# A change to a kernel

A Trainium2 kernel in raw Bass. Each change is traced through the code before it is run; then its result is given, and at the end why.

## The inputs

The reference program's inputs, by name, type and shape:

~~~text
x: float32 [16, 512, 256]
ctx_1024: float32 [16, 64, 256]
mask_SxS2_bk1: bool [512, 64]
L0_xattn_Wq: float32 [256, 256]
L0_xattn_Wk: float32 [256, 256]
L0_xattn_Wv: float32 [256, 256]
L0_xattn_wq_h: float32 [256, 16]
L0_xattn_bq_h: float32 [16]
L0_xattn_wk_h: float32 [256, 16]
L0_xattn_bk_h: float32 [16]
L0_xattn_wv_h: float32 [256, 16]
L0_xattn_bv_h: float32 [16]
L0_xattn_Wo: float32 [256, 256]
L0_ffn_w1: float32 [1024, 256]
L0_ffn_b1: float32 [1024]
L0_ffn_w2: float32 [256, 1024]
L0_ffn_b2: float32 [256]
~~~

## The kernel

This version passes the check below. Parts that the changes do not touch are left out, as marked.

~~~python
from contextlib import ExitStack
import concourse.bass as bass
from concourse import mybir
ALU = mybir.AluOpType
ACT = mybir.ActivationFunctionType
AX = mybir.AxisListType
F32 = mybir.dt.float32
F16 = mybir.dt.float16
BF16 = mybir.dt.bfloat16
U32 = mybir.dt.uint32
U8 = mybir.dt.uint8
P = 128
EPS = 1e-5
MASKED = -1000000000.0
X_SCALE = 2048.0
H_TOP = 2.0 ** 14
E_SCALE = 2.0 ** 15
MV_TOP = 2.0 ** 10
LEAST_BOUND = 1e-20
def xattn_ffn_kernel(nc, x, ctx_in, mask, Wq, Wk, Wv, wq_h, bq_h, wk_h, bk_h, wv_h, bv_h, Wo,
                     w1, b1, w2, b2, out):
    B, S, D = x.shape
    SK = ctx_in.shape[1]
    HD = wq_h.shape[1]
    H = w1.shape[0]
    T = S // P
    KD = D // P
    C = H // P
    KT = B * SK // P
    HALF = 512
    NH = B * SK // HALF
    SCORE_SCALE = float(HD) ** -0.5
    V_AT = 32
    POOL_HI = (1, 5, 6, 7)
    ACT_HI = (0, 2, 3, 4)
    TAIL = 2
    assert S == 512 and D == 256 and SK == 64 and HD == 16 and C == 8 and B % 2 == 0 and NH == 2
    x_v = x.rearrange("b (p j) d -> b p j d", p=P)
    out_v = out.rearrange("b (p j) d -> b p j d", p=P)
    with ExitStack() as stack:
        def sb(name, shape, dt=F32):
            return stack.enter_context(nc.sbuf_tensor(name, shape, dt))
        def sem(name):
            return stack.enter_context(nc.semaphore(name))
        ident = sb("ident", [P, P])
        ident16 = sb("ident16", [P, P], F16)
        ones = sb("ones", [P, P])
        sel = sb("sel", [P, V_AT + HD])
        wq_sb = sb("wq_sb", [P, KD, D])
        wk_sb = sb("wk_sb", [P, KD, D])
        wv_sb = sb("wv_sb", [P, KD, D])
        wo_sb = sb("wo_sb", [P, KD, D])
        wqT = sb("wqT", [P, KD, D])
        wkT = sb("wkT", [P, KD, D])
        wvT = sb("wvT", [P, KD, D])
# ... lines 56 to 78 left out
        neg1 = sb("neg1", [P, C * D], F16)
        neg2 = sb("neg2", [P, KD * H], F16)
        sgn1 = sb("sgn1", [P, C * D], F16)
# ... lines 82 to 94 left out
        inv_pow2 = sb("inv_pow2", [P, 1])
        h_scale = sb("h_scale", [P, 1])
        h_unscale = sb("h_unscale", [P, 1])
        abs2 = sb("abs2", [P, KD])
# ... lines 99 to 111 left out
        st = [sb(f"st{n}", [P, T, 2]) for n in range(2)]
        nmean = [sb(f"nmean{n}", [P, T]) for n in range(2)]
        vare = [sb(f"vare{n}", [P, T]) for n in range(2)]
        rstd = [sb(f"rstd{n}", [P, T]) for n in range(2)]
        nmr = [sb(f"nmr{n}", [P, T]) for n in range(2)]
        xh = [sb(f"xh{n}", [P, T, D]) for n in range(2)]
        xT_hi = sb("xT_hi", [P, KD, S], F16)
        xT_lo = sb("xT_lo", [P, KD, S], F16)
        sc = sb("sc", [P, T, SK])
        nmax = sb("nmax", [P, T])
        e_sb = sb("e_sb", [P, T, SK])
        e_hl = sb("e_hl", [P, T, 2, SK], F16)
        esum = sb("esum", [P, T])
        esum_scaled = sb("esum_scaled", [P, T])
        einv = sb("einv", [P, T])
        eT = sb("eT", [P, T, P], F16)
        x1 = sb("x1", [P, T, D])
        x1b = [sb(f"x1b{n}", [P, T, D]) for n in range(2)]
        x_hi = [sb(f"x_hi{n}", [P, KD, S], F16) for n in range(2)]
        x_lo = [sb(f"x_lo{n}", [P, KD, S], F16) for n in range(2)]
        h_sb = [sb(f"h_sb{n}", [P, S]) for n in range(4)]
        h_hi = [sb(f"h_hi{n}", [P, S], F16) for n in range(4)]
        h_lo = [sb(f"h_lo{n}", [P, S], F16) for n in range(4)]
        z_sb = [sb(f"z_sb{n}", [P, T, D]) for n in range(2)]
        psY = [stack.enter_context(nc.psum_tensor(f"psY{n}", [P, 512], F32)) for n in range(4)]
        psZ = [stack.enter_context(nc.psum_tensor(f"psZ{n}", [P, 512], F32)) for n in range(2)]
        psW = [stack.enter_context(nc.psum_tensor(f"psW{n}", [P, 512], F32)) for n in range(2)]
        loaded = {n: sem("ld_" + n) for n in
                  ("wq", "wk", "wv", "wo", "kq_heads", "v_head", "biases", "ctx", "mask", "w1", "w2", "b1", "b2")}
        consts = sem("consts")
        identity = sem("identity")
        gaps_zeroed = sem("gaps_zeroed")
        sel_ready = sem("sel_ready")
        bq_ready = sem("bq_ready")
        bias_abs_ready = sem("bias_abs_ready")
        kv_maxed = sem("kv_maxed")
        mags_ready = sem("mags_ready")
        mags_reduced = sem("mags_reduced")
        mv_steps = sem("mv_steps")
        mv_scales_ready = sem("mv_scales_ready")
        M_hi_copied = sem("M_hi_copied")
# ... lines 153 to 179 left out
        sgn1_ready = sem("sgn1_ready")
# ... lines 181 to 186 left out
        alpha1_ready = sem("alpha1_ready")
        scales_ready = sem("scales_ready")
        diag2_ready = sem("diag2_ready")
        alpha2_ready = sem("alpha2_ready")
# ... lines 191 to 196 left out
        x_turned = sem("x_turned")
        xT_hi_copied = sem("xT_hi_copied")
        xT_copied = sem("xT_copied")
        scored = sem("scored")
        sc_steps = sem("sc_steps")
        sc_maxed = sem("sc_maxed")
        exped = sem("exped")
        e_hi_done = sem("e_hi_done")
        e_split = sem("e_split")
        esum_used = sem("esum_used")
        einv_ready = sem("einv_ready")
        e_turned = sem("e_turned")
        eT_copied = sem("eT_copied")
        attended = sem("attended")
        x1_ready = sem("x1_ready")
        x1_turned = sem("x1_turned")
        hi_copied = sem("hi_copied")
        lo_copied = sem("lo_copied")
        y_ready = sem("y_ready")
        gelu_done = sem("gelu_done")
        hi_by_act = sem("hi_by_act")
        hi_by_pool = sem("hi_by_pool")
        h_lo_done = sem("h_lo_done")
        z_added = sem("z_added")
        z_scaled = sem("z_scaled")
        x1b_ready = sem("x1b_ready")
        out_ready = sem("out_ready")
        out_half_ready = sem("out_half_ready")
        wait_carrier = sem("wait_carrier")
        block = stack.enter_context(nc.Block())
        def val(i, par, per, n):
            return i * (2 * per) + (per * par + n)
        def dma_val(i, par):
            return i * 16 + 16 * (par // 2 + 1)
        def wait(eng, s, v):
            if not isinstance(v, int) or v > 0:
                eng.wait_ge(s, v)
        def wait_apart(eng, s, v):
            if not isinstance(v, int) or v > 0:
                eng.wait_ge(s, v)
                eng.sem_inc(wait_carrier, 1)
        def V_bank(n):
            return (psY + psZ + psZ)[n]
        def is_body(i, par, b):
            return isinstance(i, int) and 2 * i + par == b
        def has(i, par):
            return not isinstance(i, int) or 0 <= 2 * i + par < B
        def pipeline(eng, body, ahead=2):
            pairs = (B - ahead) // 2
            for b in range(-1, 2):
                body(b // 2, b % 2)
            with eng.Fori(1, pairs) as i:
                body(i, 0)
                body(i, 1)
            for b in range(2 * pairs, B + 1):
                body(b // 2, b % 2)
        @block.sync
        def _(sp):
            def rows(w):
                return w.rearrange("(k p) n -> p k n", p=P)
            def load_x(i, par):
                sp.dma_start(x_in[par % 2][:, :, :], x_v[i * 2 + par, :, :, :]) \
                  .then_inc(x_loaded[par % 2], 16)
# ... lines 260 to 274 left out
            def body(i, par):
                if has(i, par + 3):
                    wait(sp, x1_ready, val(i, par + 1, 1, 1))
                    load_x(i, par + 3)
                if is_body(i, par, B):
                    for n in range(2):
                        sp.wait_ge((out_ready, out_half_ready)[n], (B, 1)[n])
                        sp.dma_start(out_v[B - 1, :, 2 * n:2 * n + 2, :],
                                     z_sb[(B - 1) % 2][:, 2 * n:2 * n + 2, :]) \
                          .then_inc(out_stored[(B - 1) % 2], 16)
                elif has(i, par - 1):
                    wait(sp, out_ready, val(i, par - 1, 1, 1))
                    sp.dma_start(out_v[i * 2 + (par - 1), :, :, :], z_sb[(par - 1) % 2][:, :, :]) \
                      .then_inc(out_stored[(par - 1) % 2], 16)
            pipeline(sp, body, ahead=3)
            for n, s in enumerate(out_stored):
                sp.wait_ge(s, 16 * (B // 2 + n))
        @block.gpsimd
        def _(pool):
            nc.gpsimd.memset(ident[:, :], 0.0).then_inc(consts, 1)
            nc.gpsimd.memset(ident16[:, :], 0.0).then_inc(consts, 1)
            nc.gpsimd.memset(ones[:, :], 1.0).then_inc(consts, 1)
            nc.gpsimd.memset(mhalf[:, :], -0.5).then_inc(consts, 1)
            nc.gpsimd.memset(masked_sb[:, :, :], MASKED).then_inc(consts, 1)
            pool.wait_ge(consts, 2)
            for m in (ident, ident16):
                nc.gpsimd.affine_select(out=m[:, :], in_=m[:, :], compare_op=ALU.not_equal,
                                        fill=1.0, base=0, pattern=[[-1, P]],
                                        channel_multiplier=1).then_inc(identity, 1)
            pool.wait_ge(consts, 5)
            pool.wait_ge(identity, 2)
            nc.gpsimd.memset(wkvh[:, :, :], 0.0).then_inc(gaps_zeroed, 1)
            nc.gpsimd.memset(sel[:, :], 0.0).then_inc(gaps_zeroed, 1)
            nc.gpsimd.memset(mags[:, :], 0.0).then_inc(gaps_zeroed, 1)
            pool.wait_ge(gaps_zeroed, 3)
            def norm(i, par, n, src):
                wait_apart(pool, stats[n], val(i, par, 1, 1))
                nc.gpsimd.tensor_scalar(vare[n][:, :], st[n][:, :, 1], 1.0, EPS, ALU.mult, ALU.add) \
                    .then_inc(norm_steps[n], 1)
                nc.gpsimd.tensor_scalar(nmean[n][:, :], st[n][:, :, 0], -1.0, 1.0, ALU.mult,
                                        ALU.mult).then_inc(norm_steps[n], 1)
                wait(pool, norm_steps[n], val(i, par, 4, 2))
                nc.gpsimd.tensor_tensor(rstd[n][:, :], vare[n][:, :], mhalf[:, :], ALU.pow) \
                    .then_inc(norm_steps[n], 1)
                wait(pool, norm_steps[n], val(i, par, 4, 3))
                nc.gpsimd.tensor_tensor(nmr[n][:, :], nmean[n][:, :], rstd[n][:, :], ALU.mult) \
                    .then_inc(norm_steps[n], 1)
                wait(pool, (x_turned, x1_turned)[n], val(i, par - 1, KD, KD))
                wait_apart(pool, norm_steps[n], val(i, par, 4, 4))
                for j in range(T):
                    last = nc.gpsimd.tensor_scalar(xh[n][:, j, :], src[:, j, :],
                                                   rstd[n][:, j:j + 1], nmr[n][:, j:j + 1],
                                                   ALU.mult, ALU.add)
                last.then_inc(normed[n], 1)
            def top_of_hidden():
                pool.wait_ge(top_ready, 1)
                nc.gpsimd.partition_all_reduce(top_all[:, :], top[:, :], P,
                                               bass.bass_isa.ReduceOp.max).then_inc(top_reduced, 1)
            def hi(i, par, c):
                wait(pool, z_added, val(i, par, C, c - 3))
                wait_apart(pool, gelu_done, val(i, par, C, c + 1))
                nc.gpsimd.tensor_scalar(h_hi[c % 4][:, :], h_sb[c % 4][:, :], h_scale[:, :], 1.0,
                                        ALU.mult, ALU.mult).then_inc(hi_by_pool, 1)
            def body(i, par):
                if is_body(i, par, 0):
                    pool.wait_ge(scales_ready, 1)
                if has(i, par + 2) and not is_body(i, par, -1):
                    norm(i, par + 2, 0, x_in[par % 2])
                if has(i, par):
                    hi(i, par, 1)
                if has(i, par + 1):
                    norm(i, par + 1, 1, x1)
                if has(i, par):
                    hi(i, par, 5)
                    hi(i, par, 6)
                    hi(i, par, 7)
                if has(i, par - 1):
                    n = (par - 1) % 2
                    tiles = slice(0, 2) if is_body(i, par, B) else slice(0, T)
                    wait(pool, z_scaled, val(i, par - 1, 2, 1 if is_body(i, par, B) else 2))
                    wait(pool, x1b_ready, val(i, par - 1, 1, 1))
                    nc.gpsimd.tensor_tensor(z_sb[n][:, tiles, :], z_sb[n][:, tiles, :],
                                            x1b[n][:, tiles, :], ALU.add).then_inc(out_ready, 1)
                if has(i, par + 1):
                    n = (par + 1) % 2
                    wait(pool, x1_ready, val(i, par + 1, 1, 1))
                    wait(pool, out_ready, val(i, par - 1, 1, 1))
                    nc.gpsimd.tensor_tensor(x1b[n][:, :, :], x1[:, :, :],
                                            b2_bc[:, :].unsqueeze(1).to_broadcast([P, T, D]),
                                            ALU.add).then_inc(x1b_ready, 1)
            norm(0, 0, 0, x_in[0])
            pool.wait_ge(mags_ready, 4)
            nc.gpsimd.partition_all_reduce(mags_all[:, :], mags[:, :], P,
                                           bass.bass_isa.ReduceOp.max).then_inc(mags_reduced, 1)
            pool.wait_ge(mags_reduced, 1)
            norm(0, 1, 0, x_in[1])
            top_of_hidden()
            pool.wait_ge(loaded["b2"], 16)
            pipeline(pool, body)
        @block.scalar
        def _(act):
# ... lines 376 to 380 left out
            def copy_V(n):
                act.wait_ge(pe_V, n + 1)
                nc.scalar.activation(V_hl[:, 2 * n:2 * n + 2, 0, :],
                                     V_bank(n)[:, :].rearrange("p (b d) -> p b d", b=2),
                                     ACT.Copy, scale=mv_scale[:, 1:2]).then_inc(V_hi_copied, 1)
            def exp(i, par):
                wait(act, sc_maxed, val(i, par, 1, 1))
                wait(act, e_split, val(i, par - 1, 1, 1))
                wait(act, esum_used, val(i, par - 1, 1, 1))
                for j in range(T):
                    last = nc.scalar.activation(e_sb[:, j, :], sc[:, j, :], ACT.Exp,
                                                bias=nmax[:, j:j + 1], scale=1.0,
                                                accum_out=esum[:, j:j + 1])
                last.then_inc(exped, 1)
                wait(act, exped, val(i, par, 1, 1))
                wait(act, e_turned, val(i, par - 1, 1, 1))
                nc.scalar.activation(e_hl[:, :, 0, :], e_sb[:, :, :], ACT.Copy,
                                     scale=E_SCALE).then_inc(e_hi_done, 1)
            def gelu(i, par, c):
                wait(act, y_ready, val(i, par, C, c + 1))
                wait(act, h_lo_done, val(i, par, C, c - 3))
                nc.scalar.activation(h_sb[c % 4][:, :], psY[c % 4][:, :], ACT.Gelu,
                                     bias=b1_col[:, c:c + 1], scale=alpha1x[:, c:c + 1]) \
                    .then_inc(gelu_done, 1)
            def hi(i, par, c):
                wait(act, gelu_done, val(i, par, C, c + 1))
                wait(act, z_added, val(i, par, C, c - 3))
                nc.scalar.activation(h_hi[c % 4][:, :], h_sb[c % 4][:, :], ACT.Copy,
                                     scale=h_scale[:, :]).then_inc(hi_by_act, 1)
            def copy_xT(i, par):
                wait(act, scored, val(i, par - 1, 1, 1))
                for k in range(KD):
                    wait(act, x_turned, val(i, par, KD, k + 1))
                    nc.scalar.activation(xT_hi[:, k, :], psW[k][:, :], ACT.Copy,
                                         scale=X_SCALE).then_inc(xT_hi_copied, 1)
            act.wait_ge(pe_wT, 3)
            nc.scalar.activation(wvT[:, :, :].rearrange("p k n -> p (k n)"), psY[2][:, :],
                                 ACT.Copy).then_inc(wvT_copied, 1)
            def copy_values(n):
                act.wait_ge(khT_copied, n + 1)
                for h in range(2):
                    nc.scalar.activation(vhT[V_AT:, n * (B // 2):(n + 1) * (B // 2), h, :],
                                         psY[n][V_AT:V_AT + HD, :].rearrange("p (b t) -> p b t", t=SK),
                                         ACT.Identity, bias=bv_col[V_AT:, :], scale=1.0) \
                        .then_inc(vhT_copied, 1)
            def copy_M(n):
                for k in range(KD):
                    m = n * KD + k
                    act.wait_ge(pe_M, m + 1)
                    nc.scalar.activation(M_hl[:, k, n * (B // 2):(n + 1) * (B // 2), 0, :],
                                         (psY[2], psY[3], psZ[0], psZ[1])[m][:, :]
                                         .rearrange("p (b t) -> p b t", t=SK),
                                         ACT.Copy, scale=mv_scale[:, 0:1]).then_inc(M_hi_copied, 1)
            def copy_c(n):
                act.wait_ge(pe_c, n + 1)
                nc.scalar.activation(c_sb[:, n * HALF:(n + 1) * HALF], psY[n][:, :],
                                     ACT.Copy).then_inc(c_copied, 1)
            copy_values(0)
            copy_xT(0, 0)
# ... lines 440 to 452 left out
            def row_sums_2():
                act.wait_ge(loaded["w2"], 16)
                act.wait_ge(magnitudes1, 1)
                for k in range(KD):
                    last = nc.scalar.activation(magnitudes[:, k * H:(k + 1) * H], w2_sb[:, k, :], ACT.Abs,
                                                accum_out=abs2[:, k:k + 1])
                last.then_inc(magnitudes2, 1)
            def body(i, par):
                late, early, ffn = (has(i, par + d) for d in (1, 2, 0))
                if late:
                    wait(act, e_turned, val(i, par + 1, 1, 1))
                    wait(act, attended, val(i, par, 2, 2))
                    nc.scalar.activation(eT[:, :, :].rearrange("p j t -> p (j t)"),
                                         psW[0][:, :].bitcast(F16)[:, 0:T * P], ACT.Copy) \
                        .then_inc(eT_copied, 1)
                if is_body(i, par, -1):
                    copy_V(1)
                    row_sums_2()
                    copy_V(2)
                if is_body(i, par, 0):
                    act.wait_ge(alpha1_ready, 1)
                    act.wait_ge(b1_copied, 1)
                    act.wait_ge(scales_ready, 1)
                if ffn:
                    gelu(i, par, 0)
                    hi(i, par, 0)
                    gelu(i, par, 1)
                    gelu(i, par, 2)
                    gelu(i, par, 3)
                for b in range(2):
                    if is_body(i, par, b):
                        copy_V(4 + 2 * b)
                        copy_V(5 + 2 * b)
                if early:
                    copy_xT(i, par + 2)
                if is_body(i, par, -1):
                    copy_V(3)
                if ffn:
                    gelu(i, par, 4)
                    hi(i, par, 2)
                    hi(i, par, 3)
                    gelu(i, par, 5)
                    hi(i, par, 4)
                    gelu(i, par, 6)
                    gelu(i, par, 7)
                if late:
                    n = (par + 1) % 2
                    wait(act, y_ready, val(i, par - 1, C, C))
                    for m, k in enumerate(reversed(range(KD))):
                        wait(act, x1_turned, val(i, par + 1, KD, m + 1))
                        nc.scalar.activation(x_hi[n][:, k, :], psW[k][:, :], ACT.Copy,
                                             scale=X_SCALE).then_inc(hi_copied, 1)
                if is_body(i, par, -1):
                    act.wait_ge(pe_sgn, KD)
                    nc.scalar.activation(sgn1T[:, 1, :], psZ[1][:, :].bitcast(F16),
                                         ACT.Copy).then_inc(sgn1T_copied[1], 1)
                if early:
                    exp(i, par + 2)
            pipeline(act, body)
        @block.vector
        def _(dve):
            def raw_bn(n, src):
                for j in range(T):
                    last = nc.vector.bn_stats(st_raw[n][:, j, :], src[:, j, :])
                return last
            def bn(i, par, n):
                wait(dve, normed[n], val(i, par - 1, 1, 1))
                wait_apart(dve, raw_stats[n], val(i, par, 1, 1))
                for j in range(T):
                    last = nc.vector.bn_aggr(st[n][:, j, :], st_raw[n][:, j, :])
                last.then_inc(stats[n], 1)
            def lo(i, par, c):
                owner, chunks = (hi_by_act, ACT_HI) if c in ACT_HI else (hi_by_pool, POOL_HI)
                wait(dve, owner, val(i, par, len(chunks), chunks.index(c) + 1))
                nc.vector.scalar_tensor_tensor(out=h_lo[c % 4][:, :], in0=h_sb[c % 4][:, :],
                                               scalar=h_scale[:, :], in1=h_hi[c % 4][:, :],
                                               op0=ALU.mult, op1=ALU.subtract).then_inc(h_lo_done, 1)
            def scores(i, par):
                wait(dve, scored, val(i, par, 1, 1))
                wait(dve, exped, val(i, par - 1, 1, 1))
                b0 = i * (2 * SK) + par * SK
                ps = psW[0][:, :].rearrange("p (j n t) -> p j n t", j=T, n=2)
                nc.vector.scalar_tensor_tensor(
                    out=sc[:, :, :], in0=ps[:, :, 0, :], scalar=score_unscale[:, :],
                    in1=c_sb[:, bass.ds(b0, SK)].unsqueeze(1).to_broadcast([P, T, SK]),
                    op0=ALU.mult, op1=ALU.add).then_inc(sc_steps, 1)
                wait(dve, sc_steps, val(i, par, 3, 1))
                nc.vector.scalar_tensor_tensor(
                    out=sc[:, :, :], in0=ps[:, :, 1, :], scalar=score_unscale[:, :],
                    in1=sc[:, :, :], op0=ALU.mult, op1=ALU.add).then_inc(sc_steps, 1)
            def mask_and_max(i, par):
                wait_apart(dve, sc_steps, val(i, par, 3, 2))
                nc.vector.copy_predicated(sc[:, :, :], mask_sb[:, :, :], masked_sb[:, :, :]) \
                    .then_inc(sc_steps, 1)
                wait(dve, sc_steps, val(i, par, 3, 3))
                nc.vector.tensor_reduce(nmax[:, :], sc[:, :, :], AX.X, ALU.max, negate=True) \
                    .then_inc(sc_maxed, 1)
            def first_norm(i, par):
                n = par % 2
                wait(dve, x_loaded[n], dma_val(i, par))
                raw_bn(0, x_in[n]).then_inc(raw_stats[0], 1)
                bn(i, par, 0)
# ... lines 555 to 568 left out
            def minus_where_negative(neg, w_flat):
                nc.vector.tensor_scalar(neg[:, :], w_flat, 0.0, None, ALU.is_lt).then_inc(sgn_steps, 1)
            def signs(sgn, neg, w_flat, step, ready):
                dve.wait_ge(sgn_steps, step)
                nc.vector.scalar_tensor_tensor(out=sgn[:, :], in0=w_flat, scalar=0.0, in1=neg[:, :],
                                               op0=ALU.is_gt, op1=ALU.subtract).then_inc(ready, 1)
            def split_xT(i, par):
                for k in range(KD):
                    wait(dve, xT_hi_copied, val(i, par, KD, k + 1))
                    nc.vector.scalar_tensor_tensor(out=xT_lo[:, k, :], in0=psW[k][:, :], scalar=X_SCALE,
                                                   in1=xT_hi[:, k, :], op0=ALU.mult,
                                                   op1=ALU.subtract).then_inc(xT_copied, 1)
            def copy_V(n):
                dve.wait_ge(V_hi_copied, n + 1)
                nc.vector.scalar_tensor_tensor(
                    out=V_hl[:, 2 * n:2 * n + 2, 1, :],
                    in0=V_bank(n)[:, :].rearrange("p (b d) -> p b d", b=2),
                    scalar=mv_scale[:, 1:2], in1=V_hl[:, 2 * n:2 * n + 2, 0, :],
                    op0=ALU.mult, op1=ALU.subtract).then_inc(V_copied, 1)
# ... lines 588 to 593 left out
            for n, w in enumerate((wkT, wqT)):
                dve.wait_ge(pe_wT, n + 1)
                nc.vector.tensor_copy(w[:, :, :].rearrange("p k n -> p (k n)"), psY[n][:, :]) \
                    .then_inc(wT_copied, 1)
            dve.wait_ge(pe_kq_heads, 1)
            nc.vector.tensor_copy(wkvh[:, :, 0:HD], psY[3][:, D:D + KD * HD]
                                  .rearrange("p (k h) -> p k h", k=KD)).then_inc(kq_heads_copied, 1)
            nc.vector.tensor_copy(wqhT[:, :], psY[3][0:HD, 0:D]).then_inc(kq_heads_copied, 1)
            for k in range(KD):
                for n in range(NH):
# ... lines 604 to 616 left out
            dve.wait_ge(pe_v_head, 1)
            nc.vector.tensor_copy(wkvh[:, :, V_AT:], psY[1][:, 0:KD * HD]
                                  .rearrange("p (k h) -> p k h", k=KD)).then_inc(v_head_copied, 1)
            dve.wait_ge(pe_wo_b1, 1)
# ... lines 621 to 629 left out
            def largest_kv(n):
                dve.wait_ge(pe_kv, n + 1)
                nc.vector.tensor_reduce(kv_max[:, n:n + 1], psY[n][0:V_AT + HD, :], AX.X, ALU.max,
                                        apply_absolute_value=True).then_inc(kv_maxed, 1)
            def copy_keys(n):
                nc.vector.tensor_scalar(khT[:, n * HALF:(n + 1) * HALF], psY[n][0:HD, :],
                                        bk_col[:, :], SCORE_SCALE, ALU.add, ALU.mult) \
                    .then_inc(khT_copied, 1)
# ... lines 638 to 644 left out
            dve.wait_ge(bias_abs_ready, 2)
            for col, scale in ((0, SCORE_SCALE), (1, 1.0)):
                rows = slice(col * V_AT, col * V_AT + HD)
                nc.vector.tensor_scalar(mags[rows, col:col + 1], kv_max[rows, NH:], bias_abs[rows, :],
                                        scale, ALU.add, ALU.mult).then_inc(mags_ready, 1)
            copy_keys(1)
            dve.wait_ge(mags_reduced, 1)
# ... lines 652 to 668 left out
            for m, (k, n) in enumerate((k, n) for n in range(NH) for k in range(KD)):
                dve.wait_ge(M_hi_copied, m + 1)
                part = M_hl[:, k, n * (B // 2):(n + 1) * (B // 2), :, :]
                nc.vector.scalar_tensor_tensor(
                    out=part[:, :, 1, :], in0=(psY[2], psY[3], psZ[0], psZ[1])[m][:, :]
                    .rearrange("p (b t) -> p b t", t=SK), scalar=mv_scale[:, 0:1],
                    in1=part[:, :, 0, :], op0=ALU.mult, op1=ALU.subtract).then_inc(M_copied, 1)
# ... lines 676 to 680 left out
            def hidden_scales():
# ... lines 682 to 691 left out
                dve.wait_ge(scale_steps, 6)
                nc.vector.tensor_scalar(h_scale[:, :], inv_pow2[:, :], H_TOP, None,
                                        ALU.mult).then_inc(scales_ready, 1)
            def diagonals():
                dve.wait_ge(magnitudes2, 1)
                for k in range(KD):
                    nc.vector.tensor_scalar(diag2[:, k, :], ident[:, :], abs2[:, k:k + 1], 1.0 / H,
                                            ALU.mult, ALU.mult).then_inc(diag2_ready, 1)
            def copy_signs_2():
                for n in range(2):
                    dve.wait_ge(pe_sgn, KD + n + 1)
                    nc.vector.tensor_copy(sgn2T[:, 4 * n:4 * n + 4, :].rearrange("p c d -> p (c d)"),
                                          psZ[n][:, :].bitcast(F16)).then_inc(sgn2T_copied, 1)
            def scale_alpha2():
                dve.wait_ge(scales_ready, 1)
                dve.wait_ge(pe_alpha2, 1)
                nc.vector.tensor_scalar(alpha2_bc[:, :], psZ[0][:, 0:D], h_unscale[:, :], None,
                                        ALU.mult).then_inc(alpha2_ready, 1)
            def body(i, par):
                late, early, ffn, prev = (has(i, par + d) for d in (1, 2, 0, -1))
                if prev:
                    lo(i, par - 1, 6)
                    lo(i, par - 1, 7)
                if late:
                    wait(dve, exped, val(i, par + 1, 1, 1))
# ... lines 717 to 736 left out
                if prev:
                    m = (par - 1) % 2
                    wait(dve, z_added, val(i, par - 1, C, C))
                    if is_body(i, par, 1):
                        dve.wait_ge(alpha2_ready, 1)
# ... lines 742 to 750 left out
                    dve.wait_ge(z_scaled, 2 * B)
                    dve.wait_ge(x1b_ready, B)
                    nc.vector.tensor_tensor(z_sb[m][:, 2:4, :], z_sb[m][:, 2:4, :], x1b[m][:, 2:4, :],
                                            ALU.add).then_inc(out_half_ready, 1)
                if late:
                    m = (par + 1) % 2
                    wait(dve, einv_ready, val(i, par + 1, 1, 1))
                    wait(dve, x1b_ready, val(i, par, 1, 1))
                    for j in range(T):
                        if j % 2 == 0:
                            wait(dve, attended, val(i, par + 1, 2, j // 2 + 1))
                        last = nc.vector.scalar_tensor_tensor(
                            out=x1[:, j, :], in0=psW[j // 2][:, (j % 2) * D:(j % 2 + 1) * D],
                            scalar=einv[:, j:j + 1], in1=x_in[m][:, j, :], op0=ALU.mult, op1=ALU.add)
                    last.then_inc(x1_ready, 1)
                    wait(dve, x1_ready, val(i, par + 1, 1, 1))
                    raw_bn(1, x1).then_inc(raw_stats[1], 1)
                    bn(i, par + 1, 1)
                if ffn:
                    lo(i, par, 0)
                for b in range(2):
                    if is_body(i, par, b):
                        copy_V(4 + 2 * b)
                        copy_V(5 + 2 * b)
                if early:
                    split_xT(i, par + 2)
                if is_body(i, par, 0):
                    copy_signs_2()
                if is_body(i, par, -1):
                    signs(sgn1, neg1, w1_flat, 1, sgn1_ready)
                if ffn:
                    lo(i, par, 1)
                    lo(i, par, 2)
                    lo(i, par, 3)
                if early:
                    scores(i, par + 2)
                if ffn:
                    lo(i, par, 4)
                if early:
                    mask_and_max(i, par + 2)
                if is_body(i, par, -1):
                    copy_V(2)
                    dve.wait_ge(pe_sgn, 1)
                    nc.vector.tensor_copy(sgn1T[:, 0, :], psZ[0][:, :].bitcast(F16)) \
                        .then_inc(sgn1T_copied[0], 1)
                if ffn:
                    lo(i, par, 5)
                if late:
                    m = (par + 1) % 2
                    for n, k in enumerate(reversed(range(KD))):
                        wait(dve, hi_copied, val(i, par + 1, KD, n + 1))
                        nc.vector.scalar_tensor_tensor(out=x_lo[m][:, k, :], in0=psW[k][:, :],
                                                       scalar=X_SCALE, in1=x_hi[m][:, k, :],
                                                       op0=ALU.mult, op1=ALU.subtract) \
                            .then_inc(lo_copied, 1)
# ... lines 806 to 810 left out
        def _(pe):
            def turn_square(n, w, name):
                pe.wait_ge(loaded[name], 16)
                for k in range(KD):
                    for m in range(KD):
                        last = nc.tensor.transpose(psY[n][:, k * D + m * P:k * D + (m + 1) * P],
                                                   w[:, m, k * P:(k + 1) * P], ident[:, :])
                last.then_inc(pe_wT, 1)
            def turn_context():
                pe.wait_ge(loaded["ctx"], 16)
                for k in range(KD):
                    for h in range(NH):
                        ps = (psZ[0], psZ[1], psW[0], psW[1])[k * NH + h]
                        for t in range(HALF // P):
                            last = nc.tensor.transpose(ps[:, t * P:(t + 1) * P],
                                                       ctx_sb[:, h * (HALF // P) + t, k * P:(k + 1) * P],
                                                       ident[:, :])
                        last.then_inc(pe_ctxT, 1)
            def key_and_query_heads():
                pe.wait_ge(loaded["kq_heads"], 32)
                pe.wait_ge(wT_copied, 1)
                for m in range(KD):
                    at = D + m * HD
                    for k in range(KD):
                        nc.tensor.matmul(psY[3][:, at:at + HD], wkT[:, k, m * P:(m + 1) * P],
                                         kh_sb[:, k, :], start=(k == 0), stop=(k == KD - 1))
                pe.wait_ge(wT_copied, 2)
                for k in range(KD):
                    last = nc.tensor.matmul(psY[3][0:HD, 0:D], qh_sb[:, k, :], wqT[:, k, :],
                                            start=(k == 0), stop=(k == KD - 1))
                last.then_inc(pe_kq_heads, 1)
            def value_head():
                pe.wait_ge(loaded["v_head"], 16)
                pe.wait_ge(wvT_copied, 1)
                for m in range(KD):
                    for k in range(KD):
                        last = nc.tensor.matmul(psY[1][:, m * HD:(m + 1) * HD], wvT[:, k, m * P:(m + 1) * P],
                                                vh_sb[:, k, :], start=(k == 0), stop=(k == KD - 1))
                last.then_inc(pe_v_head, 1)
            def wo_blocks_and_b1():
                pe.wait_ge(sel_ready, 1)
                pe.wait_ge(loaded["wo"], 16)
                pe.wait_ge(loaded["b1"], 16)
                pe.wait_ge(ctxT_copied, 3)
                for k in range(KD):
                    nc.tensor.matmul(psW[0][0:V_AT + HD, 0:D], sel[:, :], wo_sb[:, k, :],
                                     start=(k == 0), stop=(k == KD - 1))
                nc.tensor.transpose(psW[0][:, D:D + C], b1_row[:, :], ident[0:C, 0:C]).then_inc(pe_wo_b1, 1)
            def keys_and_values():
                pe.wait_ge(kq_heads_copied, 2)
                pe.wait_ge(v_head_copied, 1)
                pe.wait_ge(ctxT_copied, 4)
                for n in range(NH):
                    for k in range(KD):
                        last = nc.tensor.matmul(psY[n][0:V_AT + HD, :], wkvh[:, k, :],
                                                ctxT[:, k, n * HALF:(n + 1) * HALF],
                                                start=(k == 0), stop=(k == KD - 1))
                    last.then_inc(pe_kv, 1)
            def score_weights(n):
                pe.wait_ge(khT_copied, n + 1)
                for k in range(KD):
                    nc.tensor.matmul((psY[2], psY[3], psZ[0], psZ[1])[n * KD + k][:, :],
                                     wqhT[:, k * P:(k + 1) * P], khT[:, n * HALF:(n + 1) * HALF],
                                     start=True, stop=True).then_inc(pe_M, 1)
            def score_constants(n):
                pe.wait_ge(bq_ready, 1)
                pe.wait_ge(vhT_copied, 2 * n + 2)
                nc.tensor.matmul(psY[n][:, :], bq_rep[:, :], khT[:, n * HALF:(n + 1) * HALF],
                                 start=True, stop=True).then_inc(pe_c, 1)
            def values(n):
# ... lines 881 to 887 left out
                elif n < 6:
                    pe.wait_ge(sgn1T_copied[n - 4], 1)
                    pe.wait_ge(alpha2_ready, 1)
                else:
                    pe.wait_ge(z_scaled, 2)
                for m in range(2):
# ... lines 894 to 897 left out
            def turn_signs_1():
                pe.wait_ge(sgn1_ready, 1)
                pe.wait_ge(M_copied, 4)
                for k in range(KD):
                    ps = psZ[k][:, :].bitcast(F16)
                    for c in range(C):
                        last = nc.tensor.transpose(ps[:, c * P:(c + 1) * P],
                                                   sgn1[:, c * D + k * P:c * D + (k + 1) * P], ident16[:, :])
                    last.then_inc(pe_sgn, 1)
            def turn_signs_2():
                pe.wait_ge(sgn2_ready, 1)
                pe.wait_ge(V_copied, 6)
                for n in range(2):
                    ps = psZ[n][:, :].bitcast(F16)
                    for c in range(4):
                        for k in range(KD):
                            a = k * H + (4 * n + c) * P
                            last = nc.tensor.transpose(ps[:, c * D + k * P:c * D + (k + 1) * P],
                                                       sgn2[:, a:a + P], ident16[:, :])
                    last.then_inc(pe_sgn, 1)
            def sum_alpha2():
                pe.wait_ge(diag2_ready, 2)
                pe.wait_ge(sgn1T_copied[0], 1)
                for k in range(KD):
                    last = nc.tensor.matmul(psZ[0][:, k * P:(k + 1) * P], ones[:, :], diag2[:, k, :],
                                            start=True, stop=True)
                last.then_inc(pe_alpha2, 1)
            def turn_x(i, par, n):
                wait(pe, normed[n], val(i, par, 1, 1))
                if n == 0:
                    wait(pe, x1_ready, val(i, par - 1, 1, 1))
                else:
                    wait(pe, xT_copied, val(i, par + 1, KD, KD) if has(i, par + 1) else 0)
                    wait(pe, x1_ready, val(i, par, 1, 1))
                for k in (range(KD) if n == 0 else reversed(range(KD))):
                    if n == 1 and k == 0 and has(i, par + 1):
                        wait(pe, sc_steps, val(i, par + 1, 3, 2))
                    for j in range(T):
# ... lines 936 to 938 left out
            def score(i, par):
                wait(pe, xT_copied, val(i, par, KD, KD))
                for j in range(T):
                    for n, (k, part) in enumerate((k, part) for k in range(KD) for part in (xT_hi, xT_lo)):
                        last = nc.tensor.matmul(psW[0][:, j * 2 * SK:(j + 1) * 2 * SK],
                                                part[:, k, j * P:(j + 1) * P],
                                                M_hl[:, k, i * 2 + par, :, :].rearrange("p n t -> p (n t)"),
                                                start=(n == 0), stop=(n == 2 * KD - 1))
                last.then_inc(scored, 1)
            def turn_e(i, par):
                wait(pe, e_split, val(i, par, 1, 1))
                wait(pe, lo_copied, val(i, par - 1, KD, KD))
                ps = psW[0][:, :].bitcast(F16)
                for j in range(T):
                    last = nc.tensor.transpose(ps[:, j * P:(j + 1) * P],
                                               e_hl[:, j, :, :].rearrange("p n t -> p (n t)"),
                                               ident16[:, :])
                last.then_inc(e_turned, 1)
            def attend(i, par):
                wait(pe, eT_copied, val(i, par, 1, 1))
                wait(pe, lo_copied, val(i, par - 1, KD, KD))
                wait(pe, xT_copied, val(i, par, KD, KD))
                for j in range(T):
                    for n in range(2):
                        last = nc.tensor.matmul(psW[j // 2][:, (j % 2) * D:(j % 2 + 1) * D],
                                                eT[:, j, :], V_hl[:, i * 2 + par, n, :],
                                                start=(n == 0), stop=(n == 1))
                    if j % 2:
                        last.then_inc(attended, 1)
            def first_product(i, par, c):
                if c == 0:
                    wait(pe, lo_copied, val(i, par, KD, KD))
                if is_body(i, par, 0) and c < 4:
                    pe.wait_ge(V_copied, c + 1)
                wait(pe, gelu_done, val(i, par, C, c - 3))
                slot = par % 2
                n = 0
                for k in range(KD):
                    for part in (x_hi, x_lo):
                        last = nc.tensor.matmul(psY[c % 4][:, :], sgn1T[:, k, c * P:(c + 1) * P],
                                                part[slot][:, k, :], start=(n == 0), stop=(n == 2 * KD - 1))
                        n += 1
                last.then_inc(y_ready, 1)
            def second_product(i, par, c):
                wait(pe, h_lo_done, val(i, par, C, c + 1))
                if c == 0:
                    wait(pe, z_scaled, val(i, par - 1, 2, 2))
                for j in range(T):
                    for n, part in enumerate((h_hi, h_lo)):
                        last = nc.tensor.matmul(psZ[j // 2][:, (j % 2) * D:(j % 2 + 1) * D],
                                                part[c % 4][:, j * P:(j + 1) * P], sgn2T[:, c, :],
                                                start=(c == 0 and n == 0 and j % 2 == 0),
                                                stop=(c == C - 1 and n == 1 and j % 2 == 1))
                last.then_inc(z_added, 1)
            def body(i, par):
                late, early, ffn, prev = (has(i, par + d) for d in (1, 2, 0, -1))
                if is_body(i, par, 0):
                    for k in range(KD):
                        pe.wait_ge(sgn1T_copied[k], 1)
                if ffn:
                    first_product(i, par, 0)
                if prev:
                    for c in range(C - TAIL, C):
                        second_product(i, par - 1, c)
                if late:
                    turn_e(i, par + 1)
                if ffn:
                    first_product(i, par, 1)
                if is_body(i, par, -1):
                    pe.wait_ge(V_copied, 1)
                if late:
                    attend(i, par + 1)
                if is_body(i, par, 0):
                    sum_alpha2()
                if is_body(i, par, -1):
                    values(2)
                if ffn:
                    first_product(i, par, 2)
                    first_product(i, par, 3)
                for b in range(2):
                    if is_body(i, par, b):
                        values(4 + 2 * b)
                        values(5 + 2 * b)
                if ffn:
                    first_product(i, par, 4)
                    first_product(i, par, 5)
                if early:
                    turn_x(i, par + 2, 0)
                if is_body(i, par, -1):
                    values(3)
                if ffn:
                    first_product(i, par, 6)
                if is_body(i, par, 0):
                    turn_signs_2()
                if ffn:
                    first_product(i, par, 7)
                    if is_body(i, par, 0):
                        pe.wait_ge(sgn2T_copied, 2)
                    if is_body(i, par, 1):
                        pe.wait_ge(V_copied, B // 2)
                    second_product(i, par, 0)
                if early:
                    score(i, par + 2)
                if is_body(i, par, -1):
                    turn_signs_1()
                if ffn:
                    second_product(i, par, 1)
                    second_product(i, par, 2)
                if late:
                    turn_x(i, par + 1, 1)
                if ffn:
                    for c in range(3, C - TAIL):
                        second_product(i, par, c)
# ... lines 1052 to 1073 left out
_INS = ['x', 'ctx_1024', 'mask_SxS2_bk1', 'L0_xattn_Wq', 'L0_xattn_Wk', 'L0_xattn_Wv', 'L0_xattn_wq_h',
        'L0_xattn_bq_h', 'L0_xattn_wk_h', 'L0_xattn_bk_h', 'L0_xattn_wv_h', 'L0_xattn_bv_h',
        'L0_xattn_Wo', 'L0_ffn_w1', 'L0_ffn_b1', 'L0_ffn_w2', 'L0_ffn_b2']
def kernel(**inputs):
# ... lines 1078 to 1083 left out
    for name in _INS:
        a = _np.ascontiguousarray(inputs[name])
        arrays[f"in_{name}"] = a
        args.append(nc.dram_tensor(f"in_{name}", a.shape, _mybir.dt.from_np(a.dtype), kind="ExternalInput").ap())
    out = nc.dram_tensor("out_x", arrays["in_x"].shape, _mybir.dt.float32, kind="ExternalOutput").ap()
# ... lines 1089 to 1092 left out
~~~

## The check

Each version is built for the chip and then run in the instruction-level simulator with its race detector on. The run must end, and the outputs must be finite and agree with the reference within bounds. A version can fail by a data race, a semaphore race, a deadlock, NaN or inf, wrong values, a read of memory that it has not written, or a refusal by the build. The simulator fills memory that was never written with NaN and refuses most reads of bytes that still belong to an earlier tile.

## Change 1, to the kernel above

~~~diff
--- before.py
+++ after.py
@@ -31,8 +31,6 @@
     NH = B * SK // HALF
     SCORE_SCALE = float(HD) ** -0.5
     V_AT = 32
-    POOL_HI = (1, 5, 6, 7)
-    ACT_HI = (0, 2, 3, 4)
     TAIL = 2
     assert S == 512 and D == 256 and SK == 64 and HD == 16 and C == 8 and B % 2 == 0 and NH == 2
     x_v = x.rearrange("b (p j) d -> b p j d", p=P)
@@ -129,7 +127,6 @@
         x1b = [sb(f"x1b{n}", [P, T, D]) for n in range(2)]
         x_hi = [sb(f"x_hi{n}", [P, KD, S], F16) for n in range(2)]
         x_lo = [sb(f"x_lo{n}", [P, KD, S], F16) for n in range(2)]
-        h_sb = [sb(f"h_sb{n}", [P, S]) for n in range(4)]
         h_hi = [sb(f"h_hi{n}", [P, S], F16) for n in range(4)]
         h_lo = [sb(f"h_lo{n}", [P, S], F16) for n in range(4)]
         z_sb = [sb(f"z_sb{n}", [P, T, D]) for n in range(2)]
@@ -214,8 +211,7 @@
         lo_copied = sem("lo_copied")
         y_ready = sem("y_ready")
         gelu_done = sem("gelu_done")
-        hi_by_act = sem("hi_by_act")
-        hi_by_pool = sem("hi_by_pool")
+        h_hi_done = sem("h_hi_done")
         h_lo_done = sem("h_lo_done")
         z_added = sem("z_added")
         z_scaled = sem("z_scaled")
@@ -330,24 +326,11 @@
                 pool.wait_ge(top_ready, 1)
                 nc.gpsimd.partition_all_reduce(top_all[:, :], top[:, :], P,
                                                bass.bass_isa.ReduceOp.max).then_inc(top_reduced, 1)
-            def hi(i, par, c):
-                wait(pool, z_added, val(i, par, C, c - 3))
-                wait_apart(pool, gelu_done, val(i, par, C, c + 1))
-                nc.gpsimd.tensor_scalar(h_hi[c % 4][:, :], h_sb[c % 4][:, :], h_scale[:, :], 1.0,
-                                        ALU.mult, ALU.mult).then_inc(hi_by_pool, 1)
             def body(i, par):
-                if is_body(i, par, 0):
-                    pool.wait_ge(scales_ready, 1)
                 if has(i, par + 2) and not is_body(i, par, -1):
                     norm(i, par + 2, 0, x_in[par % 2])
-                if has(i, par):
-                    hi(i, par, 1)
                 if has(i, par + 1):
                     norm(i, par + 1, 1, x1)
-                if has(i, par):
-                    hi(i, par, 5)
-                    hi(i, par, 6)
-                    hi(i, par, 7)
                 if has(i, par - 1):
                     n = (par - 1) % 2
                     tiles = slice(0, 2) if is_body(i, par, B) else slice(0, T)
@@ -398,15 +381,14 @@
                                      scale=E_SCALE).then_inc(e_hi_done, 1)
             def gelu(i, par, c):
                 wait(act, y_ready, val(i, par, C, c + 1))
-                wait(act, h_lo_done, val(i, par, C, c - 3))
-                nc.scalar.activation(h_sb[c % 4][:, :], psY[c % 4][:, :], ACT.Gelu,
+                nc.scalar.activation(psY[c % 4][:, :], psY[c % 4][:, :], ACT.Gelu,
                                      bias=b1_col[:, c:c + 1], scale=alpha1x[:, c:c + 1]) \
                     .then_inc(gelu_done, 1)
             def hi(i, par, c):
                 wait(act, gelu_done, val(i, par, C, c + 1))
                 wait(act, z_added, val(i, par, C, c - 3))
-                nc.scalar.activation(h_hi[c % 4][:, :], h_sb[c % 4][:, :], ACT.Copy,
-                                     scale=h_scale[:, :]).then_inc(hi_by_act, 1)
+                nc.scalar.activation(h_hi[c % 4][:, :], psY[c % 4][:, :], ACT.Copy,
+                                     scale=h_scale[:, :]).then_inc(h_hi_done, 1)
             def copy_xT(i, par):
                 wait(act, scored, val(i, par - 1, 1, 1))
                 for k in range(KD):
@@ -474,11 +456,9 @@
                     act.wait_ge(b1_copied, 1)
                     act.wait_ge(scales_ready, 1)
                 if ffn:
-                    gelu(i, par, 0)
-                    hi(i, par, 0)
-                    gelu(i, par, 1)
-                    gelu(i, par, 2)
-                    gelu(i, par, 3)
+                    for c in range(4):
+                        gelu(i, par, c)
+                        hi(i, par, c)
                 for b in range(2):
                     if is_body(i, par, b):
                         copy_V(4 + 2 * b)
@@ -488,13 +468,9 @@
                 if is_body(i, par, -1):
                     copy_V(3)
                 if ffn:
-                    gelu(i, par, 4)
-                    hi(i, par, 2)
-                    hi(i, par, 3)
-                    gelu(i, par, 5)
-                    hi(i, par, 4)
-                    gelu(i, par, 6)
-                    gelu(i, par, 7)
+                    for c in range(4, C):
+                        gelu(i, par, c)
+                        hi(i, par, c)
                 if late:
                     n = (par + 1) % 2
                     wait(act, y_ready, val(i, par - 1, C, C))
@@ -522,9 +498,8 @@
                     last = nc.vector.bn_aggr(st[n][:, j, :], st_raw[n][:, j, :])
                 last.then_inc(stats[n], 1)
             def lo(i, par, c):
-                owner, chunks = (hi_by_act, ACT_HI) if c in ACT_HI else (hi_by_pool, POOL_HI)
-                wait(dve, owner, val(i, par, len(chunks), chunks.index(c) + 1))
-                nc.vector.scalar_tensor_tensor(out=h_lo[c % 4][:, :], in0=h_sb[c % 4][:, :],
+                wait(dve, h_hi_done, val(i, par, C, c + 1))
+                nc.vector.scalar_tensor_tensor(out=h_lo[c % 4][:, :], in0=psY[c % 4][:, :],
                                                scalar=h_scale[:, :], in1=h_hi[c % 4][:, :],
                                                op0=ALU.mult, op1=ALU.subtract).then_inc(h_lo_done, 1)
             def scores(i, par):
@@ -768,20 +743,20 @@
                     bn(i, par + 1, 1)
                 if ffn:
                     lo(i, par, 0)
+                    lo(i, par, 1)
                 for b in range(2):
                     if is_body(i, par, b):
                         copy_V(4 + 2 * b)
                         copy_V(5 + 2 * b)
                 if early:
                     split_xT(i, par + 2)
+                if is_body(i, par, -1):
+                    signs(sgn1, neg1, w1_flat, 1, sgn1_ready)
+                if ffn:
+                    lo(i, par, 2)
+                    lo(i, par, 3)
                 if is_body(i, par, 0):
                     copy_signs_2()
-                if is_body(i, par, -1):
-                    signs(sgn1, neg1, w1_flat, 1, sgn1_ready)
-                if ffn:
-                    lo(i, par, 1)
-                    lo(i, par, 2)
-                    lo(i, par, 3)
                 if early:
                     scores(i, par + 2)
                 if ffn:
@@ -970,7 +945,7 @@
                     wait(pe, lo_copied, val(i, par, KD, KD))
                 if is_body(i, par, 0) and c < 4:
                     pe.wait_ge(V_copied, c + 1)
-                wait(pe, gelu_done, val(i, par, C, c - 3))
+                wait(pe, h_lo_done, val(i, par, C, c - 3))
                 slot = par % 2
                 n = 0
                 for k in range(KD):
~~~

### Trace

**Step 1. The diff, hunk by hunk.**
- `POOL_HI`, `ACT_HI` are removed. The visible uses, in the old `lo`, go too.
- `h_sb` (four [P, 512] F32 tensors, SBUF) is removed.
- `hi_by_act`, `hi_by_pool` are replaced by one `h_hi_done`.
- Pool: `hi` goes, with its waits on `z_added`, `gelu_done` and `scales_ready`.
- ACT `gelu` writes `psY[c % 4]` in place and loses the `h_lo_done` wait.
- ACT `hi` reads `psY[c % 4]` and does all eight chunks.
- ACT body: gelu/hi pairs 0..3, then `copy_V`, `copy_xT`, then pairs 4..7.
- DVE `lo` waits on `h_hi_done` and reads `psY[c % 4]`.
- DVE body: `lo` 1 moves before `copy_V`; `signs` moves ahead of `lo` 2 and 3; `copy_signs_2` moves behind `lo` 3.
- PE `first_product` waits on `h_lo_done`, not `gelu_done`.

**Step 2. Operand legality.** `gelu` has F32 PSUM input and output on ScalarE. The Trainium skill's PSUM page allows ScalarE to read PSUM and to write it with a 4-byte dtype. `hi` reads F32 PSUM and writes F16 SBUF. `lo` has `in0=psY[c % 4]`, `in1=h_hi[c % 4]` in SBUF and `h_scale` in SBUF, so one tensor input comes from PSUM. All operands start at partition 0. The [P, 512] F32 shape fills exactly one 2 KiB bank. These forms are legal, and SBUF use only falls.

**Step 3. Can PE overwrite a bank before its last reader?** The readers of chunk c in bank c%4 are `gelu`, `hi` and `lo`. The next writer is `first_product` c+4, with `wait(pe, h_lo_done, val(i, par, C, c - 3))`. DVE increments once per chunk in the order 0..5 in a body and 6, 7 at the start of the next.
- Body 0, c=0..3: values -3..0, skipped; `pe.wait_ge(V_copied, c + 1)` guards the V data in psY.
- Body 0, c=4: value 1, `lo` 0 complete. c=7: value 4, `lo` 3 complete.
- Body 1, c=0: 8-3=5, so `lo` 4 of body 0. c=3: 8, so `lo` 7.
- Last body B-1, c=7: 8(B-1)+4, its own `lo` 3.

Each value names the previous user of the same bank, and `lo` c itself follows `hi` c, which follows `gelu` c. The bank is free before PE writes.

**Step 4. Do ACT and DVE meet in one bank?** `gelu` c is ordered after PE by `y_ready` c+1. `hi` waits for `gelu_done` c+1, an ACT-side completion, so the in-place result has landed. `lo` waits for `h_hi_done` 8b+c+1. While DVE reads bank c%4, ACT may run `gelu` c+1, in another bank. `gelu` c+4 needs `y_ready` c+5, behind `lo` c. ACT's next access to that same bank is therefore ordered; no collision remains among the three engines.

**Step 5. Reuse of `h_hi` and `h_lo`.** `hi` c overwrites `h_hi[c%4]`; its old readers are `second_product` c-4 and `lo` c-4. `z_added` at `c - 3` covers the first, and `second_product` had waited for `h_lo_done` c-3, covering the second. `lo` c overwrites `h_lo[c%4]`, read by the same product; `h_hi_done` carries the `z_added` wait forward. For body 1, c=0: `z_added` ≥ 5, product 4 of body 0, which read slot 0. The lost direct wait in `gelu` thus leaves no gap.

**Step 6. First reads of the scales.** ACT in body 0 keeps `act.wait_ge(scales_ready, 1)` before `gelu`. DVE `lo` 0 follows ACT's `hi` 0. Pool no longer reads `h_scale`, so its dropped wait has no remaining reader.

**Step 7. Does the first half of body 0 lock?** PE: products 0..3 are gated by V copies, not by `h_lo_done`. ACT then performs pairs 0..3; `hi` 3 has `z_added` value 0, skipped. DVE runs `lo` 0, `lo` 1, then `copy_V(4)`, `copy_V(5)`. PE issues `values(4)`, `values(5)` before `first_product` 4, so these copies do not need product 4. Part of `values` is left out; its place in PE order is unchanged.

Products 4 and 5 need `lo` 0 and 1, which stand ahead of `split_xT`. Then `turn_x(i, par + 2, 0)` feeds ACT `copy_xT`, which feeds DVE `split_xT`. Would `lo` 1 behind `split_xT` matter? It is in front now, so that cycle is absent. Product 6 needs `lo` 2, behind `split_xT`; but PE issued `turn_x` before product 6, so this closes too.

**Step 8. The moved `copy_signs_2`.** It waits `pe_sgn` up to KD+2=4, from `turn_signs_2`, issued after product 6. Product 6 needs `h_lo_done` 3, meaning `lo` 2, which DVE now does first. Product 7 needs `lo` 3, also in front. `turn_signs_2` needs `V_copied` 6, supplied by the copies before `split_xT`. PE then waits for `sgn2T_copied` 2 before product 0 of the second layer. No edge points backward. The moved `signs` call occurs only in body -1, where no `lo` runs, so its relative place is unchanged.

**Step 9. The second half on ACT.** `hi` 4 waits for `second_product` 0, behind `first_product` 7. Does 7 need `hi` 4? It needs only `lo` 3. `hi` 5 waits for product 1, behind `score`; `score` needs `xT_copied`, done before `lo` 2. `hi` 7 waits for product 3, behind `turn_x(i, par + 1, 1)`. That needs `sc_steps`, given by `scores` before DVE reaches `lo` 4, and `normed[1]`, from Pool. `turn_x` is partly omitted; its printed waits suffice here. Products 4 and 5 need `lo` 4 and 5, reached after `hi` 4 and 5. ACT then copies x_hi, and DVE follows with x_lo. No cycle appears.

**Step 10. Across bodies, middle and last.** In body 1, PE's product 0 needs `lo` 4 of body 0 and product 1 `lo` 5, both in the earlier DVE body. Products 2 and 3 need `lo` 6 and 7, DVE's first work. `hi` 3 needs `z_added` 8: PE's tail products 6 and 7 follow first product 0. ACT's leading eT copy needs `turn_e` and the prior `attended`, neither needing its new gelus. `values(6)` waits `z_scaled` 2 in body 1, before DVE's `lo` 0 in queue order. In body B, DVE performs `lo` 6 and 7 from the still intact banks 2 and 3; PE issues no new first product.

**Step 11. Order lost through Pool.** Was another buffer protected by the removed Pool waits? `xh` still waits for `x_turned` or `x1_turned`; `st` is rewritten only after `normed`. DVE's next write to `x1` follows Pool's read through `normed[1]`, `turn_x`, `x1_turned`, ACT's `hi_copied` and DVE's wait on it; `x1b_ready` covers the other Pool read. `z_sb` keeps `z_scaled` and `out_ready`. The intermediate Pool calculations retain their `norm_steps` waits.

**Step 12. Values.** The Gelu result stays F32, and `hi`/`lo` use the same factor. Both halves derive from the same stored value. The next `start=True` product overwrites the bank; the PSUM page says engine writes do not alter accumulation bits, and that start clears them. The split is therefore unchanged numerically apart from which engine rounds some high halves.

**Step 13. Weighing.** No certain or possible fault was found. The riskiest new access is DVE's read of `psY[c % 4]` against the next first product; `wait(pe, h_lo_done, val(i, par, C, c - 3))` closes it. The residual risk lies in omitted lines that might use a removed name or depend on the changed queue order. The forecast is a pass.

Verdict before the run: it passes the check (chance of passing: 88 in 100).

### Result

The version passed the check. It also gave the right result on a Trainium2 chip.

## Why change 1 passed

A near version deadlocked:

~~~text
DeadlockException: Deadlock detected!
simulate(): machine quiescent with 23 timeline(s) still parked — deadlock:
  core 0 I-1147: parked on SemWait { wait: SyncWait { sync_type: semaphore, id: 177, ant_name: Some("xT_hi_copied"), wait_mode: sem_ge_imm, wait_value: Some(5), wait_reg: None }, receive_overhead_ns: 7 }
  core 0 I-1837: parked on SemWait { wait: SyncWait { sync_type: semaphore, id: 197, ant_name: Some("h_lo_done"), wait_mode: sem_ge_imm, wait_value: Some(2), wait_reg: None }, receive_overhead_ns: 29 }
[cut]
~~~

From that version to this one:

~~~diff
--- before.py
+++ after.py
@@ -744,4 +744,5 @@
                 if ffn:
                     lo(i, par, 0)
+                    lo(i, par, 1)
                 for b in range(2):
                     if is_body(i, par, b):
@@ -750,12 +751,11 @@
                 if early:
                     split_xT(i, par + 2)
+                if is_body(i, par, -1):
+                    signs(sgn1, neg1, w1_flat, 1, sgn1_ready)
+                if ffn:
+                    lo(i, par, 2)
+                    lo(i, par, 3)
                 if is_body(i, par, 0):
                     copy_signs_2()
-                if is_body(i, par, -1):
-                    signs(sgn1, neg1, w1_flat, 1, sgn1_ready)
-                if ffn:
-                    lo(i, par, 1)
-                    lo(i, par, 2)
-                    lo(i, par, 3)
                 if early:
                     scores(i, par + 2)
~~~

The fragile place is the position of `lo(i, par, 1)` on DVE. The Gelu result now stays in `psY[c % 4]`, so PE may refill a bank only after `lo` has read it: `wait(pe, h_lo_done, val(i, par, C, c - 3))`. For chunk 5 of body 0 that value is 2, which needs `lo` 1.

PE issues `first_product(i, par, 5)` before `turn_x(i, par + 2, 0)`. ACT's `copy_xT` needs that turn, and DVE's `split_xT` needs `copy_xT`. `lo` 1 must therefore stand before `split_xT`, as it does here.

The near version had it behind. Its message shows `h_lo_done` parked at 2, chunk 5's value, and `xT_hi_copied` parked at 5, which is the first wait of `split_xT(i, par + 2)` in body 0 (2·2 + 1). The wait names and values match PE and DVE holding each other, with `turn_x` queued behind PE's wait.

The same edit puts `lo` 2 ahead of `copy_signs_2()`. The latter needs `turn_signs_2`, queued behind product 6, whose wait is 3, met by `lo` 2. The old order would have closed a second cycle there (not run).

The deciding rule comes from the code: each in-order queue must issue a wait's producer before anything that depends on that wait. In the starting kernel product 5 waited for `gelu_done` 2, so `lo` could follow `split_xT`.

The trace in hindsight. The forecast was right. Step 7 decided it: products 4 and 5 need `lo` 0 and 1, both ahead of `split_xT`, "so that cycle is absent". That is the cycle of the near version's message. Step 8 closed the second one, at `copy_signs_2`, and step 3 the reuse of the banks, with values that recount correctly. One remark in step 1 is false but harmless: `signs` already stood ahead of `lo` 2 and 3, and what it moved ahead of is `copy_signs_2`; the two run in different bodies, so nothing depends on it. Steps 7, 9 and 10 leaned partly on left-out lines of `values`, `turn_x` and the increments of `z_scaled`; the pass settles that doubt for the simulator, and the correct chip result agrees.

To carry over. When a PSUM bank's release moves from an early reader's semaphore to a later one's, compute the release value for each refill and check that its producer on the in-order queue stands ahead of every wait that depends on work queued behind that refill.
